# A change to a kernel

A Trainium2 kernel in Tile. Each change is traced through the code before it is run; then its result is given, and at the end why.

## The inputs

From the reference program:

~~~python
kernel_name = 'mk_conv_preact_d4_conv_nhwc16_321fe6'
~~~

The reference program's inputs, by name, type and shape:

~~~text
x: float32 [1024, 16, 16, 16]
L0_conv_core0: float32 [1, 16, 16, 16]
L0_conv_core1: float32 [16, 16, 16, 16]
L0_conv_core2: float32 [16, 16, 16, 1]
L1_conv_conv1_w: float32 [16, 1, 3, 3]
L1_conv_conv1_b: float32 [16]
L1_conv_conv2_w: float32 [16, 1, 3, 3]
L1_conv_conv2_b: float32 [16]
L1_conv_fc0_w: float32 [128, 48]
L1_conv_fc0_b: float32 [128]
L1_conv_fc1_w: float32 [16, 128]
L1_conv_fc1_b: float32 [16]
L2_conv_filters: float32 [3, 3, 16, 16]
L2_conv_bias: float32 [16]
L3_conv_conv1_w: float32 [16, 1, 3, 3]
L3_conv_conv1_b: float32 [16]
L3_conv_conv2_w: float32 [16, 1, 3, 3]
L3_conv_conv2_b: float32 [16]
L3_conv_fc0_w: float32 [128, 48]
L3_conv_fc0_b: float32 [128]
L3_conv_fc1_w: float32 [16, 128]
L3_conv_fc1_b: float32 [16]
~~~

## The kernel

This version passes the check below. Parts that the changes do not touch are left out, as marked.

~~~python
from collections import defaultdict
from contextlib import ExitStack
import concourse.bass as bass
import concourse.tile as tile
from concourse import mybir
from concourse._compat import with_exitstack
from concourse.masks import make_identity
F32 = mybir.dt.float32
BF16 = mybir.dt.bfloat16
AF = mybir.ActivationFunctionType
ALU = mybir.AluOpType
AX = mybir.AxisListType
ENG = mybir.EngineType
ORDERED = {ENG.PE, ENG.DVE, ENG.Activation, ENG.Pool, ENG.SP}
PSUM = bass.MemoryType.PSUM
B, S, C = 1024, 16, 16
P = 128
NB = 512
NCH = B // NB
NL = 32
HID = 128
# ... lines 22 to 35 left out
def row_tiles(r):
    lines = defaultdict(list)
# ... lines 38 to 45 left out
    tiles = defaultdict(lambda: [None, None])
# ... lines 47 to 66 left out
def conv_preact_kernel(ctx: ExitStack, tc: tile.TileContext, a: dict, out: bass.AP):
    nc = tc.nc
    V, A, G, T = nc.vector, nc.scalar, nc.gpsimd, nc.tensor
    ctx.enter_context(tc.manual_schedule(engines=ORDERED))
    const = ctx.enter_context(tc.tile_pool(name="const", bufs=1))
    big = ctx.enter_context(tc.tile_pool(name="big", bufs=1))
    dram = ctx.enter_context(tc.tile_pool(name="dram", bufs=1, space=bass.MemoryType.DRAM))
    XN = [big.tile([P, NL, NB], F32, tag=f"xn{i}", name=f"xn{i}") for i in range(2)]
# ... lines 75 to 79 left out
    xr = [dram.tile([2, S, P, NB], F32, tag=f"xr{n}", name=f"xr{n}") for n in range(NCH)]
    pool = {}
    def stage(es, sb, ps):
        for key, sizes, kw in (("sb", sb, {}), ("ps", ps, {"space": PSUM})):
            p = es.enter_context(
                tc.tile_pool(name=f"{key}{len(pool)}", bufs=1, reuse_waits="tile", **kw)
            )
            pool[key] = p, sizes
        pool[len(pool)] = None
    def work(shape, tag, name, dt=F32):
        p, sizes = pool["sb"]
        return p.tile(shape, dt, tag=tag, name=name, bufs=sizes[tag])
    either = [0]
    def bank(shape, tag, name):
        p, sizes = pool["ps"]
        if tag == "mw":
            either[0] ^= 1
            tag = "mw"[either[0]]
        return p.tile(shape, F32, tag=tag, name=name, bufs=sizes[tag])
# ... lines 99 to 123 left out
    for hf in range(2):
        rows = slice(64 * hf, 64 * hf + 64)
# ... lines 126 to 155 left out
    nca = dict(
# ... lines 157 to 159 left out
        w1=pack[:, 769:833].rearrange("p (v m) -> p v m", v=2),
    )
    def nca_weights(pre, room):
# ... lines 163 to 212 left out
        def dense0():
            pt = psum([16, 3, HID], pre + "pt")
# ... lines 215 to 233 left out
        def dense1():
            pt = psum([P, 16], pre + "pt1")
# ... lines 236 to 248 left out
        def taps():
            for n, terms in enumerate(TERMS):
                for s, kw in terms:
                    rows = slice(32 * s, 32 * s + 3)
                    V.tensor_copy(tk[rows, n], tc3[rows, :, kw])
            for s in range(3):
                for g in range(4):
                    r0 = 32 * g + 3 * s
# ... lines 257 to 262 left out
        def order():
            for f in range(2):
                for k in range(3 - f):
                    for g in range(4):
                        qs = [q for q in (1, 2, 3) if channel(q, k, g) + f >= C]
# ... lines 268 to 282 left out
        def slots(n, i):
            return [6 * k + 3 * n + i for k in range(3)] if n < 2 else [12 + 3 * n + i]
        turn = [0]
        def fold(n):
            steps = []
            for f in range(2):
# ... lines 289 to 301 left out
                def make(f=f, e=e):
                    pe = [bank([P, NB], "w", pre + "pe") for _ in range(2)]
                    for g in range(4):
                        rows = slice(64 * (g // 2), 64 * (g // 2) + 36)
# ... lines 306 to 309 left out
                    for g in range(4):
                        rows = slice(64 * (g // 2), 64 * (g // 2) + 36)
                        A.copy(e[rows, NB * (g % 2) : NB * (g % 2) + NB], pe[g % 2][rows])
                def send(e=e, uses=uses):
                    for k, s, v in uses:
                        for hh in range(2):
                            r0 = 64 * hh + 12 * k
                            G.dma_start(
                                wy.rearrange("q g v h s k -> v s (q g) h k")[
                                    v, s, :, 8 * hh : 8 * hh + 8
                                ],
                                e[r0 : r0 + 12].rearrange("p (h k) -> p h k", h=8),
                            )
                steps += [make, send]
            return steps
        steps = [inputs, dense0, bias_lines, bias_rows, dense1, taps, order, xpats]
# ... lines 326 to 329 left out
    def conv_weights():
# ... lines 331 to 338 left out
        with nc.allow_non_contiguous_dma(reason="weights"):
# ... lines 340 to 347 left out
            for wh in range(2):
                for y in range(3):
                    for e in range(2):
                        r0 = 32 * (y + e)
                        G.dma_start(hn[r0 + wh : r0 + 32 : 2, wh, e], f[y, 2 - 2 * wh])
            for m in range(4):
                for v in range(2):
                    G.dma_start(
                        b2[32 * m + v : 32 * m + 32 : 2], a["L2_conv_bias"].unsqueeze(1)
                    )
        def spread():
            for y in range(3):
                V.tensor_copy(fw[:, y], fn[:, y].rearrange("p (w v) o -> p w o v", v=2))
            for wh in range(2):
                V.tensor_copy(hw[:, wh, :, :, 1 - wh], hn[:, wh])
        return spread
    g_dram = dram.tile([2, 4, P, 2, 4, P], F32, tag="g_dram", name="g_dram")
    xb = {
        (b, n): dram.tile([P, S, NB], F32, tag=f"xb{b}{n}", name=f"xb{b}{n}")
# ... lines 367 to 372 left out
        ([(1, 1, 1)], {(0, 1): 1, (0, 0): -1}),
        ([(0, 0, 1), (1, 1, 1)], {(0, 0): 1, (1, 1): 1}),
        ([(1, 0, 1), (1, 1, 1)], {(0, 0): 1}),
        ([(0, 1, 1), (1, 1, -1)], {(0, 1): 1, (1, 1): 1}),
        ([(0, 0, 1), (0, 1, 1)], {(1, 1): 1}),
# ... lines 378 to 389 stand in the diff
        x = flat[:, 0:8192].rearrange("p (b t n i) -> p b t n i", b=2, t=8, n=2)
        e = flat[:, 8192:14336].rearrange("p (k t i) -> p k t i", k=3, t=8)
        return x, e
    def part_lines(p):
        return XN[p % 2][:, 0:16].rearrange("p (b t) i -> p b t i", b=2)
    mr = [
        XN[n].rearrange("p n b -> p (n b)")[:, 14336:15360].rearrange("p (k i) -> p k i", k=2)
        for n in range(NCH)
    ]
    raw = XN[0].rearrange("p n b -> p (n b)")[:, 10240:14336].rearrange("p (t i) -> p t i", t=8)
    def train_setup(room):
        c1s = room[:, 0:1024].rearrange("p (h x r k) -> p h x r k", h=2, x=4, r=4)
        c1t = room[:, 1024:2048].rearrange("p (h x m) -> p h x m", h=2, x=4)
        c1n = work([P, 2, NB], "t4", "core1")[:, :, 0:256]
        r = work([P, NB], "n", "cores")
        c2 = r[:, 0:256]
        c0n = r[:, 256:288].rearrange("p (t k) -> p t k", t=2)
        c0r = work([P, NB], "s", "core0")[:, 0:256].rearrange("p (t n k) -> p t n k", t=2, n=8)
# ... lines 408 to 410 left out
        for g in range(4):
            nc.sync.dma_start(
                c2[32 * g : 32 * g + 16], a["L0_conv_core2"].rearrange("r o i k -> r (o i k)")
            )
        core1 = a["L0_conv_core1"].rearrange("k o i q -> o k (i q)")
        for wv in range(4):
            for a2 in range(2):
                r0 = 64 * (wv // 2) + 32 * a2 + wv % 2
                (A if wv < 2 else G).dma_start(
                    c1n[r0 : r0 + 31 : 2],
                    core1[8 * a2 + wv : 8 * a2 + wv + 5 : 4].rearrange("h k f -> k h f"),
                )
        G.memset(room[:, 0:1024], 0.0)
        for t in range(2):
            V.tensor_copy(c0r[:, t], c0n[:, t].unsqueeze(1).broadcast_to([P, 8, S]))
        def sums():
            t = st0["A"] = work([P, 3, P], "A", "A")
            pt = bank([P, 2, P], "o", "pc0")
            for e in range(2):
                T.transpose(pt[:, e], c0r[:, e].rearrange("p n k -> p (n k)"), ident)
            pt = pt.rearrange("p e (o b i) -> p b i e o", b=2, i=8)
            for b in range(2):
                A.copy(t[:, b].rearrange("p (i e o) -> p i e o", e=2, o=8), pt[:, b])
            V.tensor_tensor(t[:, 2], t[:, 0], t[:, 1], ALU.add)
        def cores():
            for h in range(2):
                G.tensor_copy(
                    c1s[:, h, :, :, 0:16], c1n[:, h].rearrange("p (x r k) -> p x r k", x=4, r=4)
                )
            for h in range(2):
                pt = bank([P, 4, P], "o", "pc1")
# ... lines 442 to 468 stand in the diff
            if own:
                st["t"], st["q"] = parts[0](), parts[1]()
                return add(1)()
            st["t"] = work([P, 2, NB], "t4", name)
            V.tensor_tensor(st["t"], parts[0](), parts[1](), ALU.add)
# ... lines 474 to 482 left out
        def last():
            st["s"] = work([P, NB], "s", name + "s")
# ... lines 485 to 487 left out
    def squares(X, l0, n, on_act):
        def piece(l):
            def go():
                q = work([P, 2, NB], "t4", "sq")
                if on_act:
                    A.activation(q, X[:, l : l + 2], AF.Square)
                else:
                    V.tensor_tensor(q, X[:, l : l + 2], X[:, l : l + 2], ALU.mult)
                return q
            return go
        return [piece(l) for l in range(l0, l0 + n, 2)]
    def each(X, l0, n, m, op):
        def piece(l):
            def go():
                part = X[:, l : l + 2]
                V.tensor_tensor(part, part, m().unsqueeze(1).broadcast_to([P, 2, NB]), op)
            return (1.2, go)
# ... lines 505 to 512 left out
    def held(st, q=0):
        def copy():
            st["m", q] = work([P, NB], "s", "m")
            A.copy(st["m", q], st["p"])
# ... lines 517 to 519 left out
        for i, step in enumerate(steps):
# ... lines 521 to 523 left out
    def rstd(st, rows=slice(0, P)):
# ... lines 525 to 538 left out
        fn.beside = True
# ... lines 540 to 546 left out
    def norm_lines(X, on_act=True):
        parts = [lambda l=l: X[:, l : l + 2] for l in range(0, NL, 2)]
        s1, steps = line_sum(parts, "s1", False)
        s2, more = line_sum(squares(X, 0, NL, on_act), "s2", True, not on_act)
        st = {}
# ... lines 552 to 557 left out
        def keep():
            st["ve"] = work([P, NB], "n", "ve")
            V.tensor_scalar(st["ve"], st["v"], GN_EPS, None, ALU.add)
        subs = each(X, 0, NL, lambda: st["m", 0], ALU.subtract)
        mean, var = beside_dense(mean), beside_dense(var)
        steps = steps + [5, mean, 2, held(st), 2] + centred(subs, more)
# ... lines 564 to 573 left out
        steps = [(2, begin), (1.2, add)]
# ... lines 575 to 577 left out
    def parts_cw(X, on_act, paced_from=4):
        st = {}
        N = defaultdict(list)
        for q in range(4):
            l0 = 8 * q
            parts = [lambda l=l: X[:, l : l + 2] for l in range(l0, l0 + 8, 2)]
            s1, more1 = line_sum(parts, "s1", False)
            s2, more2 = line_sum(squares(X, l0, 8, on_act), "s2", True, not on_act)
# ... lines 586 to 592 left out
            rows = slice(32 * q, 32 * q + 32)
# ... lines 594 to 621 left out
    def norm_cw(X, on_act):
        st, N = parts_cw(X, on_act)
        sums, sq, hold = N["sums"], N["sq"], N["held"]
        mean, var, keep, spread = N["mean"], N["var"], N["keep"], N["spread"]
        steps = sums[0] + woven(sums[1], (2, mean[0]), (3, hold[0])) + [1] + sq[0]
# ... lines 627 to 635 left out
    def scaled(N, qs):
        steps = [N["spread"][qs[0]], 2, N["held"][qs[0]], 2]
        for q in qs:
            mul = N["mul"][q]
            if q < qs[-1]:
# ... lines 641 to 643 left out
    def load_wc(X, src):
        return [
            lambda wh=wh, h=h: nc.sync.dma_start(X[:, 16 * wh + h : 16 * wh + h + 2], rows_wc(src, wh, h, 2))
            for wh in range(2)
            for h in range(0, S, 2)
        ]
    def load_cw(X, src):
        return [
            lambda q=q, w=w: nc.sync.dma_start(
                X[:, 8 * q + w : 8 * q + w + 2], src[w : w + 2, q].rearrange("w p b -> p w b")
# ... lines 654 to 658 left out
        return t[i % 8, i // 8]
    def rows_wc(t, wh, h, n=1):
        t = t[4 * wh : 4 * wh + 4].rearrange("w q (c h) b -> (w q c) h b", h=S)
        return t[:, h : h + n]
    def rows_in(t, w):
# ... lines 664 to 670 stand in the diff
            queue.dma_start(
                slots[:, 4 * half + bg],
                a["x"][b0 : b0 + P, 8 * half : 8 * half + 8].rearrange("b h w c -> b (h w c)"),
            )
        def stats(half, bg):
            if half == 0 and bg == 0:
                st["b"] = work([P, NB], "s", "bn")[:, 0:384].rearrange(
                    "p (g k f e) -> p g k f e", g=4, k=8, f=2
                )
            x = slots[:, 4 * half + bg].rearrange("p (q g i) -> p q g i", g=8, i=2)
            for g in range(8):
                V.bn_stats(st["b"][:, bg, g, half], x[:, :, g])
        def turn(h, wh):
            pt = bank([P, 4, P], tag[0], "ptin")
            for bg in range(4):
                x = slots[:, 4 * (h // 8) + bg].rearrange("p (h w f) -> p h w f", h=8, w=2)
                T.transpose(pt[:, bg], x[:, h % 8, wh], ident)
            pt = pt.rearrange("p g b -> p (g b)")
            if n == 0 and h < 8:
                A.copy(X[:, 1, 4 * wh + h - 4] if h >= 4 else raw[:, 4 * wh + h], pt)
                return
            if h % 2 == 0:
                st["l"] = work([P, 2, NB], "t4", "lines")
            A.copy(st["l"][:, h % 2], pt)
            if h % 2 == 1:
                G.dma_start(
                    xr[n][wh, h - 1 : h + 1].rearrange("h p b -> p h b"), st["l"]
                )
        def aggregate(bg):
            if bg == 0:
                t = work([P, NB], "n", "small")
# ... lines 702 to 707 left out
        def root():
            V.tensor_scalar(st["ve"], st["mv"][:, :, :, 1], GN_EPS, None, ALU.add)
            A.activation(st["t"], st["ve"], AF.Sqrt)
# ... lines 711 to 717 left out
        def widen(k):
            st["e", k] = e = work([P, NB], "s", "wide").rearrange("p (g f) -> p g f", g=4)
            src = st["mv"][:, :, :, 0] if k == 0 else st["r"]
            for bg in range(4):
                V.tensor_copy(
                    e[:, bg].rearrange("p (w g i) -> p w g i", w=8, i=2),
                    src[:, bg].unsqueeze(1).unsqueeze(3).broadcast_to([P, 8, 8, 2]),
                )
        def spread(k):
            pt = bank([P, 4, P], tag[0], "ptmr")
            for bg in range(4):
                T.transpose(pt[:, bg], st["e", k][:, bg], ident)
            A.copy(mr[n][:, k], pt.rearrange("p g b -> p (g b)"))
        def kept(b):
            for wh in range(2):
                G.dma_start(
                    xr[n][wh, 4 * b : 4 * b + 4].rearrange("h p b -> p h b"),
                    (X[:, 1] if b else raw)[:, 4 * wh : 4 * wh + 4],
                )
        loads = [lambda half=half, bg=bg: load(half, bg) for half in range(2) for bg in range(4)]
        stat = [[(2.6, lambda half=half, bg=bg: stats(half, bg)) for bg in range(4)] for half in range(2)]
        lines = [
            [
                (1, lambda h=h, wh=wh: turn(h, wh))
                for b in (2 * half, 2 * half + 1)
                for wh in range(2)
                for h in range(4 * b, 4 * b + 4)
# ... lines 745 to 747 left out
        for bg in range(4):
            stat[1].insert(2 * bg + 1, (0.6, lambda bg=bg: aggregate(bg)))
        tail = [(0.2, root), (0.6, lambda: widen(0)), 1, (1, newton), (0.6, lambda: widen(1)), 1]
        return loads, stat, lines, tail, [lambda: spread(0), lambda: spread(1)], kept
    def centre_scale(out, x, n, cols, k):
        m = mr[n][:, k, cols].unsqueeze(1).broadcast_to([P, out.shape[1], cols.stop - cols.start])
        V.tensor_tensor(out, out if k else x, m, ALU.mult if k else ALU.subtract)
    def first_normed(b, i):
        X, E = part_tile(0)
        cols = slice(256 * i, 256 * i + 256)
        def op(t, k):
            x = X[:, b, t : t + 4, i]
            centre_scale(x, x if b else raw[:, t : t + 4, cols], 0, cols, k)
        return [(1.2, lambda t=t, k=k: op(t, k)) for t in (0, 4) for k in range(2)]
    def combined(p, ks=range(5)):
        X, E = part_tile(p)
        def op(t, k):
            h = slice(t, t + 4)
            x = {(b, n): X[:, b, h, n] for b in range(2) for n in range(2)}
# ... lines 767 to 776 stand in the diff
    def raw_piece(b, n, l, k):
        return xr[n][l // 4 % 2, 8 * b + 4 * (l // 8) + l % 4 : 8 * b + 4 * (l // 8) + l % 4 + k].rearrange(
            "h p b -> p h b"
        )
    full = slice(0, NB)
    def part_steps(p):
        blocks = OUTER[p][0]
        L = part_lines(p).rearrange("p b t i -> p (b t) i")
        b, n, _ = blocks[0]
        fresh = (b, n) not in made
        steps = [
            (0, lambda l=l: nc.sync.dma_start(
                L[:, l : l + 4], raw_piece(b, n, l, 4) if fresh else xb[b, n][:, l : l + 4]
            ))
            for l in range(0, 16, 4)
        ] + [8]
        if fresh:
            made.add((b, n))
            for l in range(0, 16, 2):
                x = L[:, l : l + 2]
                steps += [(1.2, lambda x=x, k=k: centre_scale(x, x, n, full, k)) for k in range(2)]
                if l % 4 == 2:
# ... lines 799 to 804 stand in the diff
            made.add((b1, n1))
            t = {}
            def fetch(l):
                if l < 16:
                    t[l] = work([P, 2, NB], "t4", "piece")
                    nc.sync.dma_start(
                        t[l], raw_piece(b1, n1, l, 2) if fresh1 else xb[b1, n1][:, l : l + 2]
                    )
            def scale(l, k):
                centre_scale(t[l], t[l], n1, full, k)
                if k:
                    nc.sync.dma_start(xb[b1, n1][:, l : l + 2], t[l])
            def add(l):
                x = L[:, l : l + 2]
                V.tensor_tensor(x, x, t[l], ALU.add if sign > 0 else ALU.subtract)
            steps += [(0, lambda: fetch(0)), 4]
            for l in range(0, 16, 2):
                steps.append((0, lambda l=l: fetch(l + 2)))
                if fresh1:
# ... lines 824 to 830 stand in the diff
                xf[1][n][w // 2].rearrange("q (c v h) b -> v (q c) h b", v=2, h=S)[w % 2],
                xr[n][w // 8, :, 16 * (w % 8) : 16 * (w % 8) + 16].rearrange("h f b -> f h b"),
                accum_op=ALU.add,
            )
        return [(1, lambda w=w: add(w)) for w in vs]
    def output_steps(n):
        steps = []
        lines = xf[4][n].rearrange("w q (c v h) b -> h (q c v) w b", v=2, h=S)
        def load(h, st):
            st["x"] = work([P, 8, P], "xs", "xs")
            for g in range(4):
                nc.sync.dma_start(st["x"][32 * g : 32 * g + 32], lines[h][:, :, P * g : P * g + P])
        def turn(h, st):
            st["o"] = work([P, 4, S, S], "xo", "xo")
# ... lines 845 to 854 left out
        sts = [{} for _ in range(S)]
# ... lines 856 to 861 left out
    st0 = {}
    def layer_train():
        st = st0
        units = [(ph, q, w) for ph in range(7) for q in range(4) for w in range(2)]
        def coefs(p):
            if p == 7:
                return
            al0, al1 = al_c[:, 0:1], al_c[:, 1:2]
            A0, A1, D = (st["A"][:, j] for j in range(3))
            R = st["R", p] = work([P, P], "R", "R")
            x, s = [(D, al1), (A1, al1), (D, al0), (A0, al0), (A1, al_d), (A0, al0), (A0, al_d)][p]
            if p == 6:
                V.tensor_scalar(R, x, s, -1.0, ALU.mult, ALU.mult)
            else:
                V.tensor_scalar(R, x, s, None, ALU.mult)
            if p == 3:
                V.scalar_tensor_tensor(R, A1, al1, R, ALU.mult, ALU.add)
        def gload(u, h):
            if u >= len(units):
                return
            ph, q, w = units[u]
            g = st["g", u, h] = work([P, 4, P], "gq", "gq")
            src = g_dram[h, q].rearrange("(w k v) i o f -> w o k (v i) f", w=2, v=2)[w]
            for r in range(4):
                nc.sync.dma_start(g[32 * r : 32 * r + 32], src[r])
        def build(u, h):
            if u >= len(units):
                return
            R, g = st["R", units[u][0]], st["g", u, h]
            w = st["w", u, h] = work([P, 2, 2, 4, P], "w1" if h else "w0", "w")
            pw = [bank([P, 2, 2, P], "w", "pw") for _ in range(4)]
            for v in range(2):
                for i in range(2):
                    for r in range(4):
                        rows = slice(32 * r, 32 * r + 32)
                        T.matmul(pw[r][:, v, i], g[rows, 2 * v + i], R[rows], start=True, stop=True)
            for r in range(4):
                A.copy(
                    w.rearrange("p i b t m -> p (i b t) m")[:, :, 32 * r : 32 * r + 32].rearrange(
                        "p k (v o) -> p v k o", v=2
                    ),
                    pw[r].rearrange("p v i (k o) -> p v (i k) o", o=S),
                )
        def block(u, a2, b):
            return st["w", u, a2][:, :, b].rearrange("p i t m -> p i (t m)")
        def mix(u, what):
            if u >= len(units):
                return
# ... lines 910 to 925 stand in the diff
            return st[what, u]
        def tiles(t, a2, q, w):
            return t[4 * a2 + w : 4 * a2 + w + 3 : 2, q].rearrange("w p b -> p w b")
        def store(u):
            ph, q, w = units[u]
            r = st["r", u]
            goes = OUTER[ph][1]
            if -1 in goes.values():
                neg = work([P, 2, NB], "t4", "neg")
                A.mul(neg, r, -1.0)
            for (a2, n), sign in goes.items():
                first = all((a2, n) not in OUTER[j][1] for j in range(ph))
                src = r if sign > 0 else neg
                if first:
                    nc.sync.dma_start(tiles(xf[1][n], a2, q, w), src)
                else:
                    G.dma_start(tiles(xf[1][n], a2, q, w), src, accum_op=ALU.add)
        def pieces(u, k):
            ph, q, w = units[u]
            what, where, goes = INNER[k]
            def go(i):
                X, E = part_tile(ph)
                if i == 0:
                    if k == 0:
                        st["r", u] = work([P, 2, NB], "r", "r0")
                    st["po"] = bank([P, NB], "o", "po0")[:, 0:256]
                po, at = st["po"], 2 * k + i
                for t in range(4):
                    x = E[:, where, 4 * i + t] if isinstance(where, int) else X[:, where[0], 4 * i + t, where[1]]
# ... lines 955 to 979 stand in the diff
                    gather(u, k, po, goes)
                if u == len(units) - 1 and at == 13:
                    store(u)
            return [lambda: go(0), lambda: go(1)]
# ... lines 984 to 990 stand in the diff
                return
            for x, sign in goes.items():
                out = r[:, at[x]]
                if all(x not in INNER[j][2] for j in range(k)):
                    if sign > 0:
                        A.copy(out, po)
                    else:
                        A.mul(out, po, -1.0)
                else:
                    V.tensor_tensor(out, out, po, ALU.add if sign > 0 else ALU.subtract)
        steps = [
            [x for u in range(8 * ph, 8 * ph + 8) for k in range(7) for x in pieces(u, k)]
            for ph in range(7)
        ]
        return (coefs, gload, build, mix), steps
    conv = dict(
# ... lines 1007 to 1009 left out
    def layer_conv(X, n, other):
        st = {}
        pending = []
        def halo(k):
            steps = []
            def begin():
                st["h", k] = work([P, 2, 2, NB], "hx", "hx")
                if k == 0:
                    G.memset(st["h", k][0:32, :, 0], 0.0)
            def copy(b, wh):
                ls = [l for l in (4 * k - 1 + b, 4 * k + 1 + b) if 0 <= l < S]
                at = (ls[0] - (4 * k - 1 + b)) // 2
                l0 = 16 * (1 - wh) + ls[0]
                A.copy(
                    st["h", k][32 * b : 32 * b + 32, wh, at : at + len(ls)],
                    X[96 * wh : 96 * wh + 32, l0 : l0 + 2 * len(ls) - 1 : 2],
                )
            def piece(b, wh):
                return lambda: ((b, wh) == (0, 0) and begin(), copy(b, wh))
# ... lines 1029 to 1035 left out
        def across(h):
            rows = slice(0, 96 if h >= S - 2 else P)
            for wh in range(2):
                cols = slice(0, 32) if wh else slice(96, 128)
# ... lines 1040 to 1059 left out
        def step(*fs):
            def go():
                for f in fs:
                    f()
                st["n"] = st.get("n", 0) + 1
                if pending and st["n"] % 7 % 2 == 0:
                    pending.pop(0)()
            return go
# ... lines 1068 to 1074 left out
        steps = []
# ... lines 1076 to 1085 left out
    def layer_nca(X, n, l, L, xo=None):
        st = {}
# ... lines 1088 to 1091 left out
        def cols(hf):
# ... lines 1093 to 1111 left out
        def lines(m):
# ... lines 1113 to 1191 left out
        def turn(q, w2, r, hf):
            g0, n = (0, 4) if hf is None else (2 * hf, 2)
            pt = psum([P, 4, 4, 2, S], "ptx")[:, 0:n]
# ... lines 1195 to 1216 left out
        def plan():
# ... lines 1218 to 1221 left out
            left, ready = [4] * len(quads), [0.0] * len(quads)
            now, evacs, free_at, t, begun, f = [None] * 4, 0.0, [], 0, 0, 0
# ... lines 1224 to 1245 left out
        def step(slot):
            def go():
                t = st["slot"]
                if isinstance(slot, int):
                    q, w2, v, hf = quads[slot]
                    fc1(q, w2, v, hf, [st["hid", slot, j] for j in range(4)])
                else:
                    for x in slot:
                        tile_of_row(*x)
                go.dense = isinstance(slot, int)
                due = [fn for n, fn in later if n <= t]
                later[:] = [x for x in later if x[0] > t]
                for fn in due:
                    fn()
                st["slot"] = t + 1
            return go
# ... lines 1262 to 1287 left out
        def rest():
# ... lines 1289 to 1292 left out
    def run(layer, us, loads, *spans, by=0.0):
        start, main = layer
        start()
        loads, done = list(loads), 0
        todo = []
        for bg, lo, hi in spans:
            bg = [b if isinstance(b, tuple) else (1, b) if callable(b) else (b, None) for b in bg]
            idle = sum(b[0] for b in bg if b[1] is None) / (us * (hi - lo))
            less = min(1.0, 0.7 / idle) if idle else 1.0
            weight = sum(b[0] for b in bg if b[1] is not None)
            at = lo
            for cost, step in bg:
                if step is None:
                    at += cost * less / us
                else:
                    todo.append((at, step))
                    at += (hi - lo) * (1 - idle * less) * cost / weight
        todo.sort(key=lambda x: x[0])
        for i, step in enumerate(main):
            step()
            part = (i + 1) / len(main)
            while done < len(loads) and done < len(loads) * part / (by or 1e-9):
                loads[done]()
                done += 1
            while todo and (todo[0][0] < part or i == len(main) - 1):
                near = getattr(step, "dense", True) or i == len(main) - 1
                if getattr(todo[0][1], "beside", False) and not near:
                    break
                todo.pop(0)[1]()
    def put(L):
        return lambda: nc.sync.dma_start(pack, L["pack"])
    X1, X0 = XN
    gn = dict(t4=3, s=3, n=2)
    def steps_of(*more):
        return (lambda: None), [x for m in more for x in m]
    def now(steps):
        for step in steps:
# ... lines 1330 to 1376 stand in the diff
        stat[1] = [[(2.6, s1[1]), s2] for s1, s2 in zip(stat[1][0::2], stat[1][1::2])]
        stat[0] = [[x] for x in stat[0]]
# ... lines 1379 to 1408 stand in the diff
        bg = alone(N, 0) + alone(N, 1) + alone(N, 2) + rstd(nst, slice(0, 96)) + [3] + scaled(N, range(3))
        run(
            steps_of(phases[6]), 210, load_cw(X0, xf[1][0]) + [put(L1)], (bg, 0.12, 0.97), by=0.2
        )
    nst.clear()
    last = alone(N, 3) + rstd(nst, slice(96, 128)) + [3] + scaled(N, [3])
    nca_sb = dict(t4=2, s=3, n=2, wq=5, mask=1, f=5, hid=8, u=2, r=4, nx=1)
    nca_ps = dict(h=6, o=2)
    conv_sb, conv_ps = dict(gn, s=3, r=16, hx=2), dict(o=6, m=2)
    on_vector[0] = True
    with ExitStack() as es:
        shared[0] = "o"
        stage(es, nca_sb, nca_ps)
        run(
            layer_nca(X0, 0, 1, L1), 250, load_cw(X1, xf[1][1]), (last, 0.0, 0.21),
            (norm_cw(X1, False), 0.23, 1.0), by=0.3,
        )
        run(
            layer_nca(X1, 1, 1, L1), 245, load_wc(X0, xf[2][0]), (norm_lines(X0, False), 0.2, 1.0), by=0.3
        )
    with ExitStack() as es:
        shared[0] = "m"
        stage(es, conv_sb, conv_ps)
        (first0, main0), (first1, main1) = layer_conv(X0, 0, X1), layer_conv(X1, 1, X0)
        bg = norm_lines(X1)
        bg = bg[:-16] + woven(bg[-16:], *[(6 + i, copy) for i, copy in enumerate(first1)])
        run((lambda: now(first0), main0), 108, load_wc(X1, xf[2][1]), (bg, 0.09, 1.04), by=0.07)
        run(
            (lambda: None, main1), 108, load_cw(X0, xf[3][0]) + [put(L3)], (norm_cw(X0, True), 0.12, 1.06), by=0.07
# ... lines 1438 to 1441 left out
        run(layer_nca(X0, 0, 3, L3), 245, load_cw(X1, xf[3][1]), (norm_cw(X1, False), 0.2, 1.0), by=0.3)
    with ExitStack() as es:
        stage(es, dict(nca_sb, xs=2, xo=2), nca_ps)
# ... lines 1445 to 1467 left out
~~~

## The check

Each version is built for the chip and then run in the instruction-level simulator with its race detector on. The run must end, and the outputs must be finite and agree with the reference within bounds. A version can fail by a data race, a semaphore race, a deadlock, NaN or inf, wrong values, a read of memory that it has not written, or a refusal by the build. The simulator fills memory that was never written with NaN and refuses most reads of bytes that still belong to an earlier tile. Tile gives a tile its slot at its first write; tiles of one tag take their slots in the order in which the code first writes them, while other ready work may be reordered; a deadlock over slots is found when the kernel is built.

## Change 1, to the kernel above

~~~diff
--- before.py
+++ after.py
@@ -378,12 +378,12 @@
     ]
     INNER = [
         ("s2", (0, 0), {(1, 0): 1, (1, 1): -1}),
+        ("s5", (1, 1), {(0, 1): 1, (0, 0): -1}),
         ("w11", (1, 0), {(0, 0): 1, (1, 0): 1}),
-        ("s5", (1, 1), {(0, 1): 1, (0, 0): -1}),
+        ("s1", 0, {(0, 0): 1, (1, 1): 1}),
+        ("s7", 2, {(0, 0): 1}),
+        ("w01", 1, {(1, 1): 1}),
         ("w00", (0, 1), {(0, 1): 1, (1, 1): 1}),
-        ("w10", 1, {(1, 1): 1}),
-        ("w11", 0, {(0, 0): 1, (1, 1): 1}),
-        ("s7", 2, {(0, 0): 1}),
     ]
     def part_tile(p):
         flat = XN[p % 2].rearrange("p n b -> p (n b)")
@@ -442,27 +442,56 @@
                 for x in range(4):
                     T.transpose(pt[:, x], c1s[:, h, x].rearrange("p r k -> p (r k)"), ident)
                 A.copy(c1t[:, h], pt)
-        def early(h, ih, tag):
-            g = work([P, S, P], tag, "gw")
-            pg = [bank([P, 2, 256], "w", "pg") for _ in range(4)]
-            for r in range(4):
-                rows = slice(32 * r, 32 * r + 16)
-                for x in range(2):
-                    T.matmul(
-                        pg[r][:, x], c1t[rows, h, 2 * ih + x], c2[rows], start=True, stop=True
+        def gmul(pg, h, ih, x, r, q):
+            rows = slice(32 * r, 32 * r + 16)
+            T.matmul(
+                pg, c1t[rows, h, 2 * ih + x], c2[rows, 64 * q : 64 * q + 64], start=True, stop=True
+            )
+        def early():
+            g = work([P, 4, 4, P], "w0", "gw")
+            pg = [bank([P, 2, 4, 64], "w", "pg") for _ in range(4)]
+            for x in range(2):
+                for hi in range(4):
+                    for r in range(4):
+                        gmul(pg[r][:, x, hi], hi // 2, hi % 2, x, r, 0)
+            for x in range(2):
+                for r in range(4):
+                    f = 64 * x + 16 * r
+                    A.copy(
+                        g.rearrange("p k o f -> p (k o) f")[:, :, f : f + S],
+                        pg[r][:, x].rearrange("p k (o j) -> p (k o) j", j=S),
                     )
-            for r in range(4):
-                A.copy(
-                    g.rearrange("p o (x r j) -> p r x o j", x=2, r=4)[:, r],
-                    pg[r].rearrange("p x (o j) -> p x o j", j=S),
-                )
-            return g
-        def send(g, h, ih, qs):
-            nc.sync.dma_start(
-                g_dram[h, qs, :, ih].rearrange("q p o f -> p q o f"),
-                g[:, 4 * qs.start : 4 * qs.stop].rearrange("p (q o) f -> p q o f", o=4),
-            )
-        return sums, cores, early, send
+            for h in range(2):
+                nc.sync.dma_start(
+                    g_dram[h, 0].rearrange("p i o f -> p i (o f)"),
+                    g[:, 2 * h : 2 * h + 2].rearrange("p i o f -> p i (o f)"),
+                )
+        def piece(q, h, r0):
+            if r0 == 0:
+                st0["gl"] = work([P, 2, 4, P], "t4", "g")
+            g = st0["gl"]
+            pg = bank([P, 2, 2, 2, 64], "m", "pg")
+            for x in range(2):
+                for ih in range(2):
+                    for r in range(2):
+                        gmul(pg[:, x, r, ih], h, ih, x, r0 + r, q)
+            for x in range(2):
+                for r in range(2):
+                    f = 64 * x + 16 * (r0 + r)
+                    A.copy(
+                        g.rearrange("p i o f -> p (i o) f")[:, :, f : f + S],
+                        pg[:, x, r].rearrange("p i (o j) -> p (i o) j", j=S),
+                    )
+            if r0 == 2:
+                nc.sync.dma_start(
+                    g_dram[h, q].rearrange("p i o f -> p (i o f)"),
+                    g.rearrange("p i o f -> p (i o f)"),
+                )
+        rest = [
+            (0.6, lambda q=q, h=h, r0=r0: piece(q, h, r0))
+            for q in range(1, 4) for h in range(2) for r0 in (0, 2)
+        ]
+        return sums, cores, early, rest
     def line_sum(parts, name, own, dear=False):
         st = {}
         def first():
@@ -664,7 +693,7 @@
         return t[w // 2].rearrange("q (c v h) b -> v (q c) h b", v=2, h=S)[w % 2]
     def input_steps(n, tag, queue):
         st = {}
-        slots = XN[1].rearrange("p n b -> p (n b)").rearrange("p (s f) -> p s f", s=8)
+        slots = XN[1 - n].rearrange("p n b -> p (n b)").rearrange("p (s f) -> p s f", s=8)
         X = part_lines(0)
         def load(half, bg):
             b0 = n * NB + bg * P
@@ -767,10 +796,10 @@
             e = [E[:, j, h] for j in range(3)]
             out, y, z, f = [
                 (x[1, 0], x[1, 0], x[0, 0], ALU.subtract),
+                (e[0], x[0, 0], x[1, 1], ALU.add),
+                (e[2], x[1, 0], e[0], ALU.add),
                 (e[1], x[0, 0], x[0, 1], ALU.add),
                 (x[0, 1], x[0, 1], x[1, 1], ALU.subtract),
-                (e[0], x[0, 0], x[1, 1], ALU.add),
-                (e[2], x[1, 0], e[0], ALU.add),
             ][k]
             V.tensor_tensor(out, y, z, f)
         return [(1.2, lambda t=t, k=k: op(t, k)) for k in ks for t in (0, 4)]
@@ -799,6 +828,8 @@
                     steps.append((0, lambda l=l: nc.sync.dma_start(
                         xb[b, n][:, l - 2 : l + 2], L[:, l - 2 : l + 2]
                     )))
+        if p == 1:
+            return steps + from_first() + combined(p)
         if len(blocks) > 1:
             b1, n1, sign = blocks[1]
             fresh1 = (b1, n1) not in made
@@ -824,7 +855,30 @@
                     steps += [(1.2, lambda l=l, k=k: scale(l, k)) for k in range(2)]
                 steps += [(1.2, lambda l=l: add(l)), 1]
         return steps + combined(p)
-    made = set()
+    made = {(0, 0)}
+    def from_first():
+        X0, X1 = part_tile(0)[0], part_tile(1)[0]
+        def keep(b, n, t, src):
+            nc.sync.dma_start(
+                xb[0, 0][:, 8 * b + t : 8 * b + t + 4, 256 * n : 256 * n + 256], src
+            )
+        def same(b, t):
+            x = X0[:, b, t : t + 4, b]
+            keep(b, b, t, x)
+            V.tensor_tensor(X1[:, b, t : t + 4, b], X1[:, b, t : t + 4, b], x, ALU.subtract)
+        def back(b, t, st):
+            st["t"] = work([P, 4, 256], "t4", "piece")
+            V.tensor_tensor(st["t"], X0[:, b, t : t + 4, 1 - b], X0[:, 1 - b, t : t + 4, 1 - b], ALU.add)
+            keep(b, 1 - b, t, st["t"])
+        def less(b, t, st):
+            x = X1[:, b, t : t + 4, 1 - b]
+            V.tensor_tensor(x, x, st["t"], ALU.subtract)
+        steps = [(1.2, lambda b=b, t=t: same(b, t)) for b in range(2) for t in (0, 4)]
+        for b in (1, 0):
+            for t in (0, 4):
+                st = {}
+                steps += [(1.2, lambda b=b, t=t, st=st: back(b, t, st)), (1.2, lambda b=b, t=t, st=st: less(b, t, st))]
+        return steps
     def residual_steps(n, vs):
         def add(w):
             G.dma_start(
@@ -910,16 +964,17 @@
             x, y, f, out = dict(
                 s2=((1, 0), (1, 1), ALU.add, "s2"),
                 s5=((0, 0), (0, 1), ALU.add, "s5"),
+                s1=((1, 1), (0, 0), ALU.add, "s2"),
                 s7=((0, 1), (1, 1), ALU.subtract, "s5"),
-                w10=((1, 0), (0, 0), ALU.subtract, None),
-                w11=((1, 1), (0, 0), ALU.add, None),
+                w01=((1, 0), (0, 0), ALU.subtract, None),
             )[what]
+            into = block(u, 0, 1)
             x, y = block(u, *x), block(u, *y)
             if out:
                 t = st[what, u] = work([P, 2, 4, P], out, what)
                 V.tensor_tensor(t.rearrange("p i t m -> p i (t m)"), x, y, f)
             else:
-                V.tensor_tensor(x, x, y, f)
+                V.tensor_tensor(into, x, y, f)
         def matrix(u, what):
             if what[0] == "w":
                 return st["w", u, int(what[1])][:, :, int(what[2])]
@@ -955,25 +1010,26 @@
                     T.matmul(
                         po, matrix(u, what)[:, i, t], x, start=i == t == 0, stop=i == 1 and t == 3
                     )
-                if at == 0:
-                    mix(u, "s5")
                 if at == 1 and u > 0:
                     store(u - 1)
                 if at == 2:
-                    mix(u, "w10")
+                    mix(u, "s1")
                 if at == 4:
+                    mix(u, "s7")
+                if at == 5:
+                    build(u + 1, 0)
+                if at == 6:
+                    mix(u, "w01")
+                if at == 7:
+                    gload(u + 2, 0)
+                if at == 9:
                     build(u + 1, 1)
-                if at == 6:
-                    mix(u, "s7")
+                if at == 11:
                     gload(u + 2, 1)
-                if at == 7:
-                    mix(u, "w11")
-                if at == 9:
-                    build(u + 1, 0)
-                if at == 10:
-                    gload(u + 2, 0)
-                if at == 11:
+                if at == 12:
                     mix(u + 1, "s2")
+                if at == 13:
+                    mix(u + 1, "s5")
                 if at == 12 and (q, w) == (2, 0):
                     coefs(ph + 1)
                 if i == 1:
@@ -984,7 +1040,7 @@
         def gather(u, k, po, goes):
             r = st["r", u].rearrange("p a (n i) -> p (a n) i", n=2)
             at = {x: 2 * x[0] + x[1] for x in goes}
-            if k in (3, 5):
+            if k in (2, 3, 6):
                 lo, hi = sorted(at.values())
                 part = r[:, lo : hi + 1 : hi - lo]
                 V.tensor_tensor(part, part, po.unsqueeze(1).broadcast_to([P, 2, 256]), ALU.add)
@@ -1330,47 +1386,48 @@
             step = step[1] if isinstance(step, tuple) else step
             if callable(step):
                 step()
-    def beside(xs, ys):
-        pause = [(2.6, t) for t in (12, 8, 1, 1, 6, 14, 10, 18)] + [(1.6, 1)] * (len(xs) - 8)
-        return [z for x, y, (s, t) in zip(xs, ys, pause) for z in (x, s, y, s, t)]
-    L1, make1 = nca_weights("L1_conv_", XN[0][:, 0:16])
-    L3, make3 = nca_weights("L3_conv_", XN[0][:, 16:32])
+    def paused(xs):
+        pause = [12, 8, 2, 2, 6, 12, 10, 12] + [2.5] * (len(xs) - 8)
+        return [z for x, t in zip(xs, pause) for z in (x, t)]
+    L1, make1 = nca_weights("L1_conv_", XN[1][:, 0:16])
+    L3, make3 = nca_weights("L3_conv_", XN[1][:, 0:16])
     with ExitStack() as es:
-        stage(es, dict(gn, w1=2, w0=1, s2=1, s5=1, r=2, gq=3, R=2, A=1), dict(w=4, m=1, o=3))
-        sums, cores, early, send = train_setup(XN[0].rearrange("p n b -> p (n b)")[:, 8192:10240])
+        stage(es, dict(gn, w1=1, w0=2, s2=1, s5=1, r=2, gq=3, R=2, A=1), dict(w=4, m=1, o=3))
+        sums, cores, early, rest = train_setup(XN[0].rearrange("p n b -> p (n b)")[:, 8192:10240])
         tag = ["w"]
         loads, stat, lines, tail, (spread0, spread1), kept = input_steps(0, tag, nc.sync)
         now(loads)
         A.activation(work([P, NB], "n", "warm")[:, 0:1], ident[:, 0:1], AF.Sqrt)
         (coefs, gload, build, mix), phases = layer_train()
-        now([sums, cores] + stat[0] + stat[1] + lines[0][:4])
-        q0, qs = slice(0, 1), slice(1, 4)
-        gw = {}
-        for h, ih, where in ((1, 0, "w1"), (1, 1, "w1"), (0, 0, "w0"), (0, 1, "w1")):
-            g = early(h, ih, where)
-            send(g, h, ih, q0)
-            send(g, h, ih, qs)
-            i = 4 + 4 * (2 * (1 - h) + ih)
-            now(lines[0][i : i + 4] if i < 16 else [])
-            if ih == 1:
-                gload(0, h)
+        now([sums, cores] + stat[0] + stat[1])
+        coefs(0)
+        early()
+        now(lines[0][:8])
+        gload(0, 1)
+        gload(0, 0)
+        gload(1, 0)
         kept(0)
-        coefs(0)
-        now(tail[:2] + [spread0])
         build(0, 1)
-        now(tail[2:] + [spread1])
+        now(lines[0][8:12])
+        build(0, 0)
+        gload(1, 1)
+        now(lines[0][12:16])
+        kept(1)
+        now(tail[:2] + [spread0] + tail[2:] + [spread1])
+        x00, x11, x10, x01 = (first_normed(*at) for at in ((0, 0), (1, 1), (1, 0), (0, 1)))
+        now(x00[:2])
         mix(0, "s2")
-        kept(1)
-        gload(1, 1)
-        build(0, 0)
-        gload(1, 0)
-        now(first_normed(0, 0))
-        now(first_normed(1, 0) + combined(0, (0,)))
+        now(x00[2:] + x11[:2])
+        mix(0, "s5")
         coefs(1)
-        tag[0] = "mw"
+        tag[0] = "m"
+        ready = x11[2:] + x10 + combined(0, (0, 1, 2)) + x01 + combined(0, (3, 4))
         late = lines[1]
-        start = (
-            first_normed(1, 1) + first_normed(0, 1) + combined(0, (1, 2, 3, 4))
+        start = [z for i, x in enumerate(ready) for z in (x, *late[i : i + 1])]
+        start = [z for i, x in enumerate(start) for z in (x, *rest[i : i + 1])]
+        run(
+            steps_of(phases[0]), 215, (),
+            (start, 0.0, 0.13), (paused(make1), 0.02, 0.64), (part_steps(1), 0.65, 0.97),
         )
         loads, stat, lines, tail, more, _ = input_steps(1, tag, G)
         tail += [(0, more[0]), 2, (0, more[1]), 2]
@@ -1379,30 +1436,21 @@
         woven_in = [
             x for j in range(2) for i in range(4) for x in stat[j][i] + lines[j][4 * i : 4 * i + 4]
         ]
-        def mixed_in(xs, ys):
-            n = len(xs)
-            return [z for i, x in enumerate(xs) for z in (*ys[2 * i : 2 * i + 2], x)] + ys[2 * n :]
         run(
-            steps_of(phases[0]), 215, (),
-            (start, 0.0, 0.08),
-            (late[:6] + mixed_in(loads[0:4], late[6:]) + loads[4:] + woven_in + tail, 0.0, 0.62),
-            (part_steps(1), 0.63, 0.98),
+            steps_of(phases[1]), 210, (),
+            ([(0, x) for x in loads] + [12] + woven_in + tail, 0.0, 0.6), (part_steps(2), 0.66, 0.97),
         )
         run(
-            steps_of(phases[1]), 210, (),
-            (beside(make1, make3), 0.0, 0.66), (part_steps(2), 0.66, 0.98),
-        )
-        run(
-            steps_of(phases[2]), 210, (), (part_steps(3), 0.05, 0.9),
-            (residual_steps(0, range(S)), 0.1, 0.9),
+            steps_of(phases[2]), 210, (), (paused(make3), 0.02, 0.6), (part_steps(3), 0.62, 0.96),
         )
         run(
             steps_of(phases[3]), 210, (), (part_steps(4), 0.05, 0.9),
-            (residual_steps(1, range(S)), 0.1, 0.9),
+            (residual_steps(0, range(S)), 0.1, 0.9),
         )
         run(
             steps_of(phases[4]), 210, (), (part_steps(5), 0.05, 0.9),
             ([lambda: conv.update(s=conv_weights()), 60, lambda: conv["s"]()], 0.0, 0.5),
+            (residual_steps(1, range(S)), 0.1, 0.9),
         )
         run(steps_of(phases[5]), 210, (), (part_steps(6), 0.05, 0.9))
         nst, N = parts_cw(X0, True, 3)
~~~

### Trace

1. Inventory in diff order.
- `INNER`: new product order; new factors `s1`, `w01`.
- `train_setup`: `early` becomes `gmul`, `early`, `piece` and `rest`; tags `w0`, `w`, `m`, `t4`; writes `g_dram`.
- `input_steps`: slots move to `XN[1 - n]`.
- `combined`: the five operations are reordered.
- `part_steps(1)` takes its second operand through `from_first`; `made` starts with (0,0).
- `mix`: `s1` in tag `s2`, and `w01` written into block (0,1).
- `go`: `mix`, `build` and `gload` move to other values of `at`.
- `gather`: two-way add for k in (2, 3, 6).
- Driver: `w1=1, w0=2`; new prologue; `start` spread over 0.0 to 0.13; weight making, loads and residuals move to other phases.

2. Do the seven products still make a block product? M2 = s2·X00, M5 = s5·X11, M4 = w11·(X10−X00), M1 = (w11+w00)·(X00+X11), M7 = (w01−w11)·(X10+X11), M6 = (w10−w00)·(X00+X01), M3 = w00·(X01−X11). Each goes to the right quadrants. In `combined`, E2 = (X10−X00)+(X00+X11) is right, and E1 reads X01 before k=4 changes it. The algebra holds. In `gather`, k = 2, 3 and 6 are the products with two plus signs whose targets already exist: k=0 writes (1,0) and (1,1), k=1 writes (0,1) and (0,0). This closes.

3. Does a factor get overwritten too early? `s1` is mixed at 2, after the PE reads of `s2` at 0 and 1. `s7` is mixed at 4, after `s5` at 2 and 3, and reads block (0,1). `mix(u, "w01")` at 6 then overwrites that block, later on the same queue. `build(u+1, 1)` at 9 takes the single `w1` slot; its last readers are w11 at 4 and 5 and the mix at 6. `w0` has two slots for the build at 5. The order closes these reuses.

4. Does `gq=3` hold? The prologue loads (0,1), (0,0), (1,0); both builds of unit 0 release two; then (1,1) is loaded. In unit 0, (1,0) is consumed at 5 before (2,0) is loaded at 7, and (1,1) at 9 before (2,1) at 11. At most three are live. The repeated `coefs(1)` at u=4 can use the slot of the first R1, which nobody reads, while R0 stays live for later builds.

5. Is `g_dram[:, 1]` written before `gload(2, 0)` at step 7? Weight of `start`: 20·1.2 + 16·1 + 12·0.6 = 47.2, so one unit of cost is 0.13/47.2 = 0.002754. The fourth `rest` piece has 6.2 before it, position 0.017; the last has 19.8, position 0.0545. The gload of unit 2 stands at 8/112 = 0.071. Writers come first, and `run` puts them on the program in that order. For tag `t4`, one `lines` tile and one `gl` tile are live among three slots at these points. Tag `m` holds 2·2·2·64 = 512 fp32, exactly one bank. No trouble here.

6. The region that `room` and `raw` share with E. `part_tile(0)` gives `e = flat[:, 8192:14336]` with k=3, t=8, so i=256: E0 is 8192 to 10239, E1 is 10240 to 12287, E2 is 12288 to 14335. `raw` is `[:, 10240:14336]` with t=8, i=512: raw lines 0 to 3 are 10240 to 12287, lines 4 to 7 are 12288 to 14335. Thus E2 lies exactly on raw lines 4 to 7, and E1 on raw lines 0 to 3. E0 lies on c1s and c1t; its first write comes after the last `rest` piece (ready item 8 against the slot after start item 11), so those cores are no longer needed.

7. Who reads `raw` last? `first_normed(0, 1)` does: `centre_scale(x, x if b else raw[:, t : t + 4, cols], ...)` with b=0, cols 256:512. The removed order ran `first_normed(0, 1)` before `combined(0, (1, 2, 3, 4))`. The new one is `ready = x11[2:] + x10 + combined(0, (0, 1, 2)) + x01 + combined(0, (3, 4))`. Its items: 0-1 x11, 2-5 x10, 6-7 k=0, 8-9 k=1 (E0), 10-11 k=2 (E2), 12-15 x01, 16-17 k=3 (E1), 18-19 k=4.

8. By hand for E2. Item 10, k=2, t=0 writes `E[:, 2, 0:4]`, 12288 to 13311, which is raw lines 4 and 5 whole. Item 11, t=4, writes 13312 to 14335, raw lines 6 and 7. Item 14, x01 with t=4 and k=0, then computes X01[4:8] from `raw[:, 4:8, 256:512]`, columns 12544 to 12799 and so on. These now hold sums X10+X11. All are Vector operations traced in this order on one tile, and the semaphores enforce that order, so nothing races: the values are simply other data, finite. `kept(0)` saved raw to DRAM, but x01 reads SBUF. X01 lines 4 to 7 of part 0 are wrong. They feed E1 (item 17), X01−X11 (item 19), and later `from_first`, where `back(0, t)` forms X0[0, t, 1] + X0[1, t, 1] and writes `xb[0, 0]`. The damage reaches all phases that use that block.

9. Does the pacing also deliver each operand in time? `run` emits an item after step i when its position is below (i+1)/112, so PE step n sees only positions below n/112. Ready item j ≤ 16 has 2.2·j + 0.6·min(2j, 12) before it.
- First trips: item 2 sits at 3.4 for its own j=1 neighbour, position 0.0094, and X11 lines 4 to 7 are needed at step 3 (0.0268).

10. Correction of that label: the figure 3.4 belongs to item 1, the second of x11, and it is in time. Middle trip: item 6, X10−X00 for t=0, has 20.4 before it, position 0.0562; step 4 reads `X[:, 1, t, 0]` and admits only positions below 4/112 = 0.0357. The matmul therefore takes X10 without the subtraction. Item 8 (E0) is at 0.0683 against step 6, 0.0536; step 6 reads old c1s/c1t bytes. Item 10 (E2) is at 0.0804 against step 8, 0.0714. Last: item 18 has 44.8, position 0.123, against step 12, 0.107. Since the later writes are traced after the reads, the dependency becomes a write after read: ordered, and wrong for unit 0.

11. Could these early reads meet unwritten bytes? E0's area was filled by the memset and copies to c1s and c1t; raw's eight lines were filled by `turn` for h<4 on both wh. The data are finite and within the same `XN[0]` tile. No NaN follows from this.

12. Remaining places. n=1 slots in `XN[0]` cover `mr[0]`; the full `OUTER` list is left out, so whether a later part still wants it stays open. `make1` uses `XN[1][:, 0:16]`, while the late turns read slots 4 to 7, columns 8192 and up: disjoint.

13. Weighing: no printed line yields a build refusal, a slot cycle or an unordered access. Two certain value faults stand on every schedule: E2 overwrites raw lines before x01 reads them, and unit 0 multiplies operands not yet combined. Both give finite numbers, and whole halves of X01 are replaced, so the deviation should be large. The forecast is that the run ends with outputs away from the reference.

Verdict before the run: it gives wrong values (chance of passing: 4 in 100).

### Result

The version failed with a data race.

~~~text
PsumBankConflict: PSUM bank conflict (core 0): PE WRITE(pg_552) and the earlier PE WRITE(pg_552) both use PSUM bank 7, partitions 0-31, and nothing orders them: the earlier instruction is PE instruction #151 and engine PE is only synchronized with PE instructions through #146. PSUM collision: two Tensor Engine matmuls from different row tiles (stationary operands at SBUF partitions 0 and 32, tiling mode 32x128) write the same PSUM bank quadrant (partitions 0-127 and 0-127) without ordering. The PE array runs different row tiles of one tiling mode concurrently; on trn2 this is NRT error 1004 (PSUM_COLLISION) at 4 or more fp32 columns per matmul and silently wrong sums at 1-2 columns.
Prior Instruction I-553 :  PE Matmult out=[dt.float32@pg_552_set:[[512, 128], [1, 64]]] in=[dt.float32@cores_137_set+64:[[512, 16], [1, 64]], dt.float32@xn0_65_set+9216:[[16384, 16], [1, 128]]] start_tensor_calc=True stop_tensor_calc=True tile_size=(32, 128) tile_position=(0, 0) 
Current Instruction I-554 :  PE Matmult out=[dt.float32@pg_552_set+128:[[512, 128], [1, 64]]] in=[dt.float32@cores_137_set+16448:[[512, 16], [1, 64]], dt.float32@xn0_65_set+533504:[[16384, 16], [1, 128]]] start_tensor_calc=True stop_tensor_calc=True tile_size=(32, 128) tile_position=(32, 0) 
~~~

## Trying a fix

Instructions I-553 and I-554 both write `pg_552`, bank 7. In `piece`, `gmul(pg[:, x, r, ih], h, ih, x, r0 + r, q)` puts r=0 at offset 0 from SBUF partition 0 and r=1 at offset 128 from partition 32: two row tiles, one bank, and only PE queue order between them. The line `pg = bank([P, 2, 2, 2, 64], "m", "pg")` set it off; `early` and `build` keep one bank per r. Tag `m` has one slot and all eight banks are allotted, so each r needs its own tile of `m`, reused after its copies. Behind this stand the value faults of steps 8 and 10: `x01` must precede E2, and `start` must be emitted sooner. X10−X00 has 20.4 units before it: at 0.08 that is 0.0346, below 4/112.

~~~diff
--- before.py
+++ after.py
@@ -471,15 +471,14 @@
                 st0["gl"] = work([P, 2, 4, P], "t4", "g")
             g = st0["gl"]
-            pg = bank([P, 2, 2, 2, 64], "m", "pg")
-            for x in range(2):
-                for ih in range(2):
-                    for r in range(2):
-                        gmul(pg[:, x, r, ih], h, ih, x, r0 + r, q)
-            for x in range(2):
-                for r in range(2):
-                    f = 64 * x + 16 * (r0 + r)
+            for r in (r0, r0 + 1):
+                pg = bank([P, 2, 2, 64], "m", "pg")
+                for x in range(2):
+                    for ih in range(2):
+                        gmul(pg[:, x, ih], h, ih, x, r, q)
+                for x in range(2):
+                    f = 64 * x + 16 * r
                     A.copy(
                         g.rearrange("p i o f -> p (i o) f")[:, :, f : f + S],
-                        pg[:, x, r].rearrange("p i (o j) -> p (i o) j", j=S),
+                        pg[:, x].rearrange("p i (o j) -> p (i o) j", j=S),
                     )
             if r0 == 2:
@@ -1422,5 +1421,5 @@
         coefs(1)
         tag[0] = "m"
-        ready = x11[2:] + x10 + combined(0, (0, 1, 2)) + x01 + combined(0, (3, 4))
+        ready = x11[2:] + x10 + combined(0, (0, 1)) + x01 + combined(0, (2, 3, 4))
         late = lines[1]
         start = [z for i, x in enumerate(ready) for z in (x, *late[i : i + 1])]
@@ -1428,5 +1427,5 @@
         run(
             steps_of(phases[0]), 215, (),
-            (start, 0.0, 0.13), (paused(make1), 0.02, 0.64), (part_steps(1), 0.65, 0.97),
+            (start, 0.0, 0.08), (paused(make1), 0.02, 0.64), (part_steps(1), 0.65, 0.97),
         )
         loads, stat, lines, tail, more, _ = input_steps(1, tag, G)
~~~

Each `pg` now receives one row tile, and the next first write into the `m` slot waits for the Activation copies, which wait for PE; 256 fp32 fit the bank. With `x01` earlier, E2 starts at 38 units, 0.0644, below 8/112, and the later operands also meet their steps. E0 for lines 4 to 7 still follows the last `piece`. The remaining risk lies in left-out lines: slot use of tag `t4` by `make1`, and the first two `OUTER` entries. Chance of passing: 73 in 100.

The patched version passed the check.

The run confirms the three edits together, in the simulator and not on a chip. No run tested the `ready` or `start` edit alone. The bank edit cures the collision. It gives up the overlap of two row tiles in `piece`, since the second waits for the first's copies. "so each r needs its own tile of `m`" is too strong: tag `w`, with four slots, could supply one. `early` and `build` need no mending.

## Why change 1 failed

The deciding rule is in the Trainium skill's PSUM page: different row tiles may not access one bank at the same time, and software must order them. Disjoint columns do not help. The skill measured error 1004 at 4 or more fp32 columns, and each matmul of `piece` writes 64, so by that rule the chip would raise this error too. Before the change `pg[r][:, x]` kept the row tiles in separate banks.

The trace in hindsight. Step 5 went wrong: "Tag `m` holds 2·2·2·64 = 512 fp32, exactly one bank. No trouble here." It checked capacity and not which row tiles share the bank. `gmul`'s `32 * r` row start beside the single `pg`, against the removed `pg[r][:, x]`, showed the fault. Step 13's "no printed line yields ... an unordered access" repeats the error.

Recounted, the weight 47.2 and the positions of the background items in steps 5, 9 and 10 hold, with step 9's label read as step 10 corrects it. Step 5's 8/112 = 0.071 for the gload of unit 2 does not: it is issued inside step 7, which by step 9's rule admits only positions below 7/112 = 0.0625. The writer at 0.017 still comes first.

The overlap of `E[:, 2]` with `raw` lines 4 to 7 and the late operands of unit 0 also follow from the printed code. No run shows them as wrong values: the race stopped the first check, and the patched version mends them together with the race.

To carry over. When a change merges per-row-group PSUM tiles into one, list each matmul's operand start partition, its tiling mode, and its bank and quadrant: matmuls from different row tiles of one tiling mode may not write the same bank quadrant without ordering, even at disjoint columns.
